# A change to a kernel

A Trainium2 kernel in raw Bass. Each change is traced through the code before it is run; then its result is given, and at the end why.

## The inputs

From the reference program:

~~~python
kernel_name = 'mk_perceiver_d2_seqx_r4_6875f8'
~~~

The reference program's inputs, by name, type and shape:

~~~text
x: float32 [2, 256, 256]
ctx_1024: float32 [2, 4096, 256]
L0_xattn_Wq: float32 [256, 512]
L0_xattn_Wk: float32 [256, 512]
L0_xattn_Wv: float32 [256, 512]
L0_xattn_Wo: float32 [512, 256]
L0_xattn_bo: float32 [256]
L0_attn_wq: float32 [256, 256]
L0_attn_wk: float32 [256, 256]
L0_attn_wv: float32 [256, 256]
L0_attn_wgq: float32 [256, 128]
L0_attn_wgk: float32 [256, 128]
L0_attn_wgv: float32 [256, 128]
L0_attn_r_out_w: float32 [128, 256]
L0_attn_gate_local_w: float32 [16, 16]
L0_attn_gate_remote_w: float32 [16, 16]
L0_attn_w_out: float32 [256, 256]
L0_ffn_gate_w: float32 [256, 8]
L0_ffn_w1: float32 [8, 256, 1024]
L0_ffn_b1: float32 [8, 1024]
L0_ffn_w2: float32 [8, 1024, 256]
L0_ffn_b2: float32 [8, 256]
L1_xattn_wq: float32 [256, 256]
L1_xattn_bq: float32 [256]
L1_xattn_wk: float32 [256, 256]
L1_xattn_bk: float32 [256]
L1_xattn_wv: float32 [256, 256]
L1_xattn_bv: float32 [256]
L1_xattn_wo: float32 [256, 256]
L1_xattn_bo: float32 [256]
L1_attn_w: float32 [256]
L1_attn_u: float32 [256]
L1_attn_mix_k: float32 [256]
L1_attn_mix_v: float32 [256]
L1_attn_mix_r: float32 [256]
L1_attn_Wk: float32 [256, 256]
L1_attn_Wv: float32 [256, 256]
L1_attn_Wr: float32 [256, 256]
L1_attn_Wo: float32 [256, 256]
L1_ffn_Wr: float32 [8, 256]
L1_ffn_W1: float32 [8, 256, 1024]
L1_ffn_W2: float32 [8, 1024, 256]
~~~

## The kernel

This version passes the check below. Parts that the changes do not touch are left out, as marked.

~~~python
import numpy as np
import concourse.bass as bass
from concourse import mybir
from contextlib import ExitStack
F32 = mybir.dt.float32
BF16 = mybir.dt.bfloat16
F32R = mybir.dt.float32r
U32 = mybir.dt.uint32
ALU = mybir.AluOpType
ACT = mybir.ActivationFunctionType
AX = mybir.AxisListType
B, S, D = 2, 256, 256
TOK = B * S
TT = TOK // 128
CTX = 4096
CHUNK = 512
NCH = CTX // CHUNK
KT = CHUNK // 128
# ... lines 19 to 23 left out
CHUNKS = UNITS * NCH
LAG = NCH + 1
STEPS = CHUNKS + LAG
HPU0, HPU1 = 4, 8
VRING = 10
PRING = 6
def unit_of(u):
    return divmod(u, 2)
def perceiver(nc, ins, out):
    ctx = ExitStack()
    with ctx:
# ... lines 35 to 39 left out
        ones = sb("ones", [128, 128])
# ... lines 41 to 50 left out
        bias = sb("bias", [128, 16])
# ... lines 52 to 54 left out
        def at(name, start, shape, dt=F32):
            return nc.alloc_sbuf_tensor_at(name, [128, *shape], dt, offset=base + 4 * start)
        arena = at("arena", 0, [20480])[:]
        q_hi, q_hh, q_lm = (at(f"q_{part}", 20480 + 4096 * n, [16, S], F32R) for n, part in enumerate(("hi", "hh", "lm")))
        c_hi, c_lo = (at(f"c_{part}", 32768 + 1024 * n, [2, CHUNK], F32R) for n, part in enumerate(("hi", "lo")))
# ... lines 60 to 66 left out
        k0 = at("k0", 0, [LAG, HPU0, CHUNK], F32R)
        v0 = at("v0", 18432, [LAG, KT, 256])
# ... lines 69 to 71 left out
        c_hi0, c_lo0 = (at(f"c_{part}0", 41984 + 1024 * n, [2, CHUNK], F32R) for n, part in enumerate(("hi", "lo")))
        ql0 = at("ql0", 48128, [2, HPU0, S], F32R)
        den0 = at("den0", 50176, [2, S])
        mx0 = at("mx0", 50688, [2, NCH, 8])
        raw0 = at("raw0", 15360, [3, 2, 512])
        oT0 = qT
        wout0 = at("wout0", 34816, [4, D])
        ef1 = at("ef1", 0, [LAG, 2, CHUNK], F32R)
        v1 = at("v1", 9216, [VRING, KT, 16, 17])
        st1 = at("st1", 20096, [4, CHUNK], F32R)
        qm1 = at("qm1", 22144, [HPU1, S], F32R)
        qs1 = at("qs1", 24192, [2, HPU1, S], F32R)
        den1 = at("den1", 28288, [2, S])
        mx1 = at("mx1", 28800, [2, NCH, 16])
        oT1 = at("oT1", 29056, [4, TOK])
        wout1 = at("wout1", 31104, [4, D])
        qT1 = at("qT1", 39936, [2, TOK])
        nat1 = at("nat1", 40960, [3, 2, 256])
        wo_nat = at("wo_nat", 42496, [2, 256])
        P1 = at("P1", 44032, [PRING, 1024])
        wo_pad = at("wo_pad", 46080, [2, 512])
        wqT1 = at("wqT1", 47104, [2, 256])
        bank = [ctx.enter_context(nc.psum_tensor(f"bank{i}", [128, 512], F32)) for i in (0, 1)]
        score = [ctx.enter_context(nc.psum_tensor(f"score{i}", [128, 1024], F32)) for i in range(2)]
# ... lines 96 to 104 left out
        set1 = phase("set1", "w w0 whl qp q wop op res bias wT wTc pad st ones")
# ... lines 106 to 127 left out
        a0 = Phase(cross_sems, {k: 0 for k in total0})
        a1 = Phase(cross_sems, total0)
        ln_counts = dict(var=1, std=1, xn=TT, tr=1, xT=2)
        ln_sems = {k: sem(f"ln_{k}") for k in ln_counts}
# ... lines 132 to 171 stand in the diff
            eng.wait_ge(stage_done, BLOCK_ENGINES * n)
# ... lines 173 to 177 left out
        NHL, NHG, HD, LAT = 16, 8, 16, 64
# ... lines 179 to 269 left out
        before = P[:, 3, 0:128]
        @program.sync
        def _(sp):
            signal_ahead(sp, "sp")
            sp.dma_start(x[:], ins["x"].rearrange("b (u p) d -> p (b u) d", p=128)).then_inc(x_in, 16)
            def cross0():
# ... lines 276 to 292 left out
                sp.dma_start(row[0:1, 0:D], ins["L0_xattn_bo"].rearrange("(a n) -> a n", a=1)).then_inc(set0["bias"], 16)
                context(1)
                for t in range(STEPS):
                    g = t - LAG + 1
# ... lines 297 to 303 stand in the diff
                        sp.dma_start(wout0[:], ins["L0_xattn_Wo"].rearrange("(k p) n -> p k n", p=128)).then_inc(set0["wo"], 16)
            def weights1():
                for n, w in enumerate(("wq", "wk", "wv")):
                    sp.dma_start(nat1[:, n, :, :], ins[f"L1_xattn_{w}"].rearrange("(o p) n -> p o n", p=128)).then_inc(set1["w"], 16)
                sp.dma_start(wo_nat[:], ins["L1_xattn_wo"].rearrange("(o p) n -> p o n", p=128)).then_inc(set1["w"], 16)
                sp.dma_start(c_in[:], ins["ctx_1024"][0, 0:CHUNK].rearrange("(k p) d -> p k d", p=128)).then_inc(a1["ctx"], 16)
# ... lines 310 to 395 left out
        def _(pool):
# ... lines 397 to 443 left out
            def cross1():
# ... lines 445 to 460 left out
                def stage_keys(g, k):
                    rows = slice(32 * k, 32 * k + 32)
                    if k == 0:
                        pool.wait_ge(a["kl"], a.n("kl", g + 1))
                    if g and k % 2 == 0:
                        pool.wait_ge(a["s"], a.n("s", 8 * (g - 1) + 4 * (k // 2) + 4))
                    for block, part in ((0, 0), (1, 0), (2, 1)):
                        pool.tensor_copy(st1[32 * block:32 * block + 32, k, :], ef1[rows, g % LAG, part, :].bitcast(F32)).then_inc(a[f"st{k}"], 16)
                        pool.wait_ge(a[f"st{k}"], a.n(f"st{k}", 48 * g + 16 * block + 16))
                queries(0)
                for g in range(CHUNKS):
                    if g % NCH == 2 and g // NCH + 1 < UNITS:
# ... lines 473 to 510 left out
        def _(act):
# ... lines 512 to 516 left out
            def layer_norm(n):
                ln = LN[n]
                act.wait_ge(ln["var"], ln.n("var", 1))
# ... lines 520 to 534 stand in the diff
                    return unit_of(u)[1]
                def queries(u, h):
                    b, half = unit_of(u)
                    rows = slice(64 * (h % 2), 64 * (h % 2) + 64)
# ... lines 539 to 542 left out
                def weights(g, h):
                    act.wait_ge(a["s"], a.n("s", 4 * g + h + 1))
                    if g:
# ... lines 546 to 548 left out
                        else:
# ... lines 550 to 562 stand in the diff
                        act.wait_ge(a["md"], a.n("md", 16 * u))
                    act.wait_ge(a["mt"], a.n("mt", u + 1))
                    act.activation(shift[0:8, :], score[1][0:8, 0:128], ACT.Copy).then_inc(a["mr"], 1)
                    act.wait_ge(a["mr"], a.n("mr", u + 1))
                    act.dma_start(ql0[64:65, u % 2, :, :].rearrange("a h q -> a (h q)").bitcast(F32), shift[0:8, :].bitcast(F32)).then_inc(a["md"], 16)
                def mixed(u):
                    b, half = unit_of(u)
                    act.wait_ge(a["av"], a.n("av", 2 * NCH * (u + 1)))
                    act.activation(oT0[:, 2 * half:2 * half + 2, S * b:S * b + S], mix[:].rearrange("p (n q) -> p n q", n=2),
                                   ACT.Copy).then_inc(a["ob"], 1)
                def sums(u):
                    act.wait_ge(a["d"], a.n("d", u + 1))
                    if u:
                        act.wait_ge(a["o"], a.n("o", u))
                    act.activation(den0[:], bank[0][:].rearrange("p (n q) -> p n q", n=2), ACT.Copy).then_inc(a["dc"], 1)
                for t in range(STEPS):
                    g = t - LAG
                    if t == 1:
                        act.wait_ge(set0["q"], 4)
                        for h in range(HPU0):
# ... lines 583 to 604 stand in the diff
            def weights1():
                for n in range(3):
                    act.wait_ge(set1["wT"], n + 1)
                    pt = score[n // 2][:, 512 * (n % 2):512 * (n % 2) + 512]
                    if n == 2:
                        act.activation(wqT1[:], pt.rearrange("p (f n) -> p f n", f=2), ACT.Copy).then_inc(set1["wTc"], 1)
                    else:
# ... lines 612 to 618 stand in the diff
                def weights(g, n):
                    index = 8 * g + n
                    act.wait_ge(a["s"], a.n("s", index + 1))
                    if index >= PRING:
                        act.wait_ge(a["av"], a.n("av", index - PRING + 1))
                    act.activation(P1[:, index % PRING, :], score[n % 2][:], ACT.Exp).then_inc(a["p"], 1)
# ... lines 625 to 636 stand in the diff
                    act.wait_ge(a["mt"], a.n("mt", u + 1))
                    act.activation(shift[0:16, :], score[1][0:16, 0:128], ACT.Copy).then_inc(a["mr"], 1)
                    act.wait_ge(a["mr"], a.n("mr", u + 1))
                    act.dma_start(qs1[96:97, u % 2, :, :].rearrange("a h q -> a (h q)").bitcast(F32), shift[0:16, :].bitcast(F32)).then_inc(a["md"], 16)
                def mixed(u):
                    b, half = unit_of(u)
                    act.wait_ge(a["av"], a.n("av", 8 * NCH * (u + 1)))
                    act.activation(oT1[:, 2 * half:2 * half + 2, S * b:S * b + S], mix[:].rearrange("p (n q) -> p n q", n=2),
                                   ACT.Copy).then_inc(a["ob"], 1)
                def sums(u):
                    act.wait_ge(a["d"], a.n("d", u + 1))
                    if u:
                        act.wait_ge(a["o"], a.n("o", u))
                    act.activation(den1[:], score[1][:, 0:512].rearrange("p (n q) -> p n q", n=2), ACT.Copy).then_inc(a["dc"], 1)
# ... lines 651 to 674 stand in the diff
                act.activation(la_gate, bank[2][:, 0:128].rearrange("p (t h) -> p t h", t=TT), ACT.Sigmoid).then_inc(la["g"], 1)
                for t in range(TT):
                    keys, quads = 128 * la_keys[t], upto_t(la_quads, t)
# ... lines 678 to 763 left out
        def _(pe):
            mm = nc.tensor.matmul
            def layer_norm(n):
                ln = LN[n]
                pe.wait_ge(ln["xn"], ln.n("xn", TT))
                for f in range(2):
# ... lines 770 to 787 stand in the diff
                return last
            def project(dst, cols_of_k, hi, lo, wk):
                (k_hi, k_lo), cols = wk, cols_of_k
                return three(dst, [(w[:, f, cols], v[:, f, :]) for f in range(2) for w, v in ((k_hi, hi), (k_hi, lo), (k_lo, hi))])
            def project_values(dst, k, hi, lo, cols):
                keys = slice(128 * k, 128 * k + 128)
# ... lines 794 to 799 left out
            def cross0():
                a = a0
                def scores(g, h):
# ... lines 803 to 809 left out
                    for k in range(KT):
                        o, keys = score[h % 2][:, S * k:S * k + S], slice(128 * k, 128 * k + 128)
# ... lines 812 to 814 left out
                def maxima(g, h):
                    u, i = divmod(g, NCH)
                    if i == 0:
                        pe.wait_ge(a["qh"], a.n("qh", 8 * u + 2 * h + 2))
# ... lines 819 to 825 stand in the diff
                    if i == 0 and n == 0:
                        clear_mix(a, u)
                    if n == 0:
                        pe.wait_ge(a["v"], a.n("v", 2 * g + 2))
                    pe.wait_ge(a["p"], a.n("p", 4 * g + 2 * n + 2))
                    for k in range(KT):
                        for j in range(2):
                            h = 2 * n + j
                            last = mm(mix[64 * j:64 * j + 64, S * n:S * n + S], v0[:, g % LAG, k, 64 * h:64 * h + 64],
                                      P[:, h, S * k:S * k + S], start=False, stop=False, skip_group_check=True, tile_position=(0, 64 * j))
                    last.then_inc(a["av"], 1)
                def keys(g, n):
# ... lines 838 to 849 stand in the diff
                def shift_row(u):
                    pe.wait_ge(a["m"], a.n("m", u + 1))
                    if u:
                        pe.wait_ge(a["p"], a.n("p", 4 * NCH * u))
                    nc.tensor.transpose(score[1][0:8, 0:128], mneg[:, 0:8], ident[:]).then_inc(a["mt"], 1)
# ... lines 855 to 861 stand in the diff
                            last = mm(dst[64 * j:64 * j + 64, S * n:S * n + S], ones[:, 0:64], sum0[:, h, S * k:S * k + S],
                                      start=(k == 0), stop=(k == 1), tile_position=(0, 64 * j))
                    last.then_inc(a["d"], 1)
                pe.wait_ge(set0["whl"], 1)
                for t in range(STEPS):
                    g = t - LAG
                    if t == 1:
                        for n in range(4):
                            for f in range(2):
                                last = mm(score[n // 2][:, 512 * (n % 2):512 * (n % 2) + 512], raw0[:, 0, f, 128 * n:128 * n + 128], xnT[:, f, :],
                                          start=(f == 0), stop=(f == 1))
# ... lines 873 to 887 stand in the diff
                    if g >= 0:
                        mixture(g, 1)
                    if t < CHUNKS:
                        if t == 0:
# ... lines 892 to 900 stand in the diff
            def output(setup, a, oT, wout, sums):
# ... lines 902 to 912 left out
            def weights1():
                pe.wait_ge(set1["w"], 64)
                for n in range(3):
                    w = (1, 2, 0)[n]
                    for f in range(2):
                        for o in range(2):
                            last = nc.tensor.transpose(score[n // 2][:, 512 * (n % 2) + 256 * f + 128 * o:512 * (n % 2) + 256 * f + 128 * o + 128],
# ... lines 920 to 926 stand in the diff
                    pe.wait_ge(set1["wTc"], 1)
                    for n in range(2):
                        for f in range(2):
                            last = mm(score[0][:, 512 * n:512 * n + 512], wqT1[:, f, 128 * n:128 * n + 128], xnT[:, f, :], start=(f == 0), stop=(f == 1))
                        last.then_inc(set1["qp"], 1)
# ... lines 932 to 955 left out
                def maxima(g, h):
# ... lines 957 to 959 left out
# ... lines 960 to 966 stand in the diff
                    if i == 0 and quad == 0:
                        clear_mix(a, u)
                    if quad == 0:
                        pe.wait_ge(a["v"], a.n("v", values1(u, i) + 2))
                    for k in range(KT):
                        index = 8 * g + 4 * quad + k
                        pe.wait_ge(a["p"], a.n("p", index + 1))
                        for j in range(4):
                            h = 8 * (u % 2) + 4 * quad + j
                            last = mm(mix[32 * j:32 * j + 17, S * quad:S * quad + S], v1[:, (NCH * (u // 2) + i) % VRING, k, h, :],
                                      P1[:, index % PRING, S * j:S * j + S], start=False, stop=False, skip_group_check=True,
                                      tile_position=(0, 32 * j))
                        last.then_inc(a["av"], 1)
# ... lines 980 to 989 stand in the diff
                def shift_row(u):
                    pe.wait_ge(a["m"], a.n("m", u + 1))
                    if u:
                        pe.wait_ge(a["p"], a.n("p", 8 * NCH * u))
                    nc.tensor.transpose(score[1][0:16, 0:128], mneg[:, 0:16], ident[:]).then_inc(a["mt"], 1)
                def sums(u):
                    pe.wait_ge(a["ob"], a.n("ob", u + 1))
                    pe.wait_ge(a["p"], a.n("p", 8 * NCH * (u + 1)))
                    pe.wait_ge(a["mr"], a.n("mr", min(u + 2, UNITS)))
                    b, half = unit_of(u)
                    for n in range(2):
                        last = mm(score[1][:, S * n:S * n + S], den_pick[:], oT1[:, 2 * half + n, S * b:S * b + S], start=True, stop=True)
                    last.then_inc(a["d"], 1)
                for t in range(STEPS):
                    g = t - LAG
                    u, i = divmod(t, NCH)
                    if t == 0:
                        pe.wait_ge(set1["whl"], 2)
# ... lines 1008 to 1042 stand in the diff
                pe.wait_ge(la["w"], 192)
                step = [0]
                def project(pairs, out=None):
# ... lines 1046 to 1048 left out
                    dst = bank[2 + n % 2][:] if out is None else out
# ... lines 1050 to 1204 left out
            def chunk_mixture():
# ... lines 1206 to 1264 left out
                for t in range(TT):
                    if t >= 2:
                        pe.wait_ge(cm["res"], cm.n("res", t - 1))
                    for e in range(E):
                        last = mm(bank[t % 2][:, 0:D], PWT[:, e, 128 * t:128 * t + 128], yS[:, e, :], start=(e == 0), stop=(e == E - 1))
# ... lines 1270 to 1277 stand in the diff
            stage_end(pe, 1)
# ... lines 1279 to 1296 left out
        def _(dve):
# ... lines 1298 to 1303 left out
            def layer_norm(n):
# ... lines 1305 to 1311 left out
                v.tensor_scalar(mv[:, :, 1], mv[:, :, 1], EPS, None, ALU.add).then_inc(ln["var"], 1)
                dve.wait_ge(ln["std"], ln.n("std", 1))
                link(v.reciprocal(rstd[:], rstd[:]))
                for t in range(TT):
                    v.tensor_scalar(xn[:, t, :], x[:, t, :], mv[:, t, 0:1], rstd[:, t:t + 1], ALU.subtract, ALU.mult).then_inc(ln["xn"], 1)
# ... lines 1317 to 1325 stand in the diff
            def divide(a, u, oT, den):
                b, half = unit_of(u)
                out = oT[:, 2 * half:2 * half + 2, S * b:S * b + S]
                dve.wait_ge(a["dc"], a.n("dc", u + 1))
# ... lines 1330 to 1333 left out
            def cross0():
                a = a0
                def reduce(g, h):
                    u, i = divmod(g, NCH)
# ... lines 1338 to 1351 stand in the diff
                                    ALU.subtract).then_inc(a["kl"], 1)
                def low_queries(u, h):
                    b, half = unit_of(u)
                    rows = slice(64 * (h % 2), 64 * (h % 2) + 64)
# ... lines 1356 to 1360 left out
                def sums(g):
                    u, i = divmod(g, NCH)
                    low, high = P[:, 3, 0:512], P[:, 3, 512:1024]
                    dve.wait_ge(a["p"], a.n("p", 4 * g + 4))
                    if i == 0:
                        if u:
                            dve.wait_ge(a["d"], a.n("d", u))
                        v.tensor_tensor(sum0[:, 3, :], low, high, ALU.add).then_inc(a["accd"], 2)
                    else:
                        dve.wait_ge(a["accd"], a.n("accd", 2 * g))
                        v.tensor_tensor(sum0[:, 3, :], sum0[:, 3, :], low, ALU.add).then_inc(a["accd"], 1)
                        dve.wait_ge(a["accd"], a.n("accd", 2 * g + 1))
# ... lines 1373 to 1379 stand in the diff
                for t in range(STEPS):
                    g = t - LAG
                    if t == 1:
# ... lines 1383 to 1402 stand in the diff
                residual(set0)
            def residual(setup):
                for n in range(TT):
                    dve.wait_ge(setup["op"], n + 1)
                    v.tensor_tensor(x[:, n, :], bank[2 + n % 2][:, 0:D], x[:, n, :], ALU.add).then_inc(setup["res"], 1)
            def cross1():
# ... lines 1409 to 1423 left out
                def low_queries(u, h):
                    b, half = unit_of(u)
                    rows = slice(32 * (h // 2), 32 * (h // 2) + 32)
# ... lines 1427 to 1429 left out
                    v.scalar_tensor_tensor(out=qs1[32:64, u % 2, h, :], in0=qT1[rows, half, S * b:S * b + S], scalar=mask_16th[rows, h:h + 1],
                                           in1=qm1[rows, h, :].bitcast(F32), op0=ALU.mult, op1=ALU.subtract).then_inc(a["ql"], 1)
                def reduce(g, h):
                    u, i = divmod(g, NCH)
# ... lines 1434 to 1440 stand in the diff
                        dve.wait_ge(a["mt"], a.n("mt", u))
                    v.tensor_reduce(mneg[:, 0:16], mx1[:, u % 2, :, :].rearrange("p c m -> p m c"), AX.X, ALU.max, negate=True).then_inc(a["m"], 1)
# ... lines 1443 to 1449 stand in the diff
                    link(divide(a, u, oT1, den1[:]))
                    for k in (2 * half, 2 * half + 1):
                        last = v.tensor_scalar(oT1[:, k, S * b:S * b + S], oT1[:, k, S * b:S * b + S], bias[:, 4 + k:5 + k], None, ALU.add)
                    last.then_inc(a["o"], 1)
                output_weights()
# ... lines 1455 to 1461 stand in the diff
                    u, i = divmod(t, NCH)
                    if t == 1:
                        for n in range(2):
                            dve.wait_ge(set1["qp"], n + 1)
                            v.tensor_scalar(qT1[:, n, :], score[0][:, 512 * n:512 * n + 512], bias[:, n:n + 1], 16 ** -0.5, ALU.add, ALU.mult).then_inc(set1["q"], 1)
                        dve.wait_ge(set1["q"], 2)
# ... lines 1468 to 1485 stand in the diff
                        low_queries(u, 2 * i - 2)
# ... lines 1487 to 1782 left out
~~~

## The check

Each version is built for the chip and then run in the instruction-level simulator with its race detector on. The run must end, and the outputs must be finite and agree with the reference within bounds. A version can fail by a data race, a semaphore race, a deadlock, NaN or inf, wrong values, a read of memory that it has not written, or a refusal by the build. The simulator fills memory that was never written with NaN and refuses most reads of bytes that still belong to an earlier tile.

## Change 1, to the kernel above

~~~diff
--- before.py
+++ after.py
@@ -132,40 +132,45 @@
         LN = [Phase(ln_sems, {k: n * total for k, total in ln_counts.items()}) for n in range(6)]
         ring = (bank[0], bank[2], bank[3])
         mix = bank[1]
-        def freed0(t, place):
-            place -= 3
-            if place < 0:
-                t, place = t - 1, place + 15
-            if t < -1:
-                return None
-            if place == 0 and t >= 17 and t % 8 == 1:
-                return "dc", (t - 17) // 8 + 1
-            if 1 <= place < 9 and 1 <= t <= CHUNKS:
-                return "red", 8 * (t - 1) + place
-            if place in (9, 10) and 0 <= t < CHUNKS:
-                return "kl", 2 * t + place - 8
-            if place in (11, 12) and 0 <= t < CHUNKS:
-                return "v", 2 * t + place - 10
-            if place in (13, 14) and t + 1 < CHUNKS:
-                return "cl", 2 * (t + 1) + place - 12
-            return freed0(t, place)
+        order0 = ["d", "t0", "t1", "m0", "m1", "m2", "m3", "k0", "m4", "m5", "m6", "m7", "k1", "v0", "v1"]
+        even1 = ["t0", "t1", "m0", "m1", "m2", "m3", "k0", "m4", "m5", "v0", "m6", "m7", "m8", "m9", "v1", "m10", "m11", "m12", "m13", "m14", "m15"]
+        last1 = ["t0", "t1", *(f"m{n}" for n in range(16)), "k0", "v0", "v1"]
+        def order_of1(t):
+            return even1 if t % NCH else last1
+        def use0(t, use):
+            kind, n = use[0], int(use[1:] or 0)
+            if kind == "d":
+                return ("dc", (t - LAG) // NCH) if t > LAG and (t - LAG) % NCH == 0 else None
+            if kind == "m":
+                return ("red", 8 * (t - 1) + n + 1) if 1 <= t <= CHUNKS else None
+            return ({"t": "cl", "k": "kl", "v": "v"}[kind], 2 * t + n + 1) if 0 <= t < CHUNKS else None
         def values1(u, i):
             return 2 * (NCH * (u // 2) + i)
-        def freed1(t, place):
-            place -= 3
-            if place < 0:
-                t, place = t - 1, place + 21
-            if t < -1:
+        def use1(t, use):
+            kind, n = use[0], int(use[1:])
+            if kind == "m":
+                return ("red", 16 * (t - 1) + n + 1) if 1 <= t <= CHUNKS else None
+            if not 0 <= t < CHUNKS:
                 return None
-            if place < 16 and 1 <= t <= CHUNKS:
-                return "red", 16 * (t - 1) + place + 1
-            if place == 16 and 0 <= t < CHUNKS:
-                return "kl", t + 1
-            if place in (17, 18) and 0 <= t < CHUNKS and t // NCH % 2 == 0:
-                return "v", values1(t // NCH, t % NCH) + place - 16
-            if place in (19, 20) and t + 1 < CHUNKS:
-                return "cl", 2 * (t + 1) + place - 18
-            return freed1(t, place)
+            if kind == "v":
+                return ("v", values1(t // NCH, t % NCH) + n + 1) if t // NCH % 2 == 0 else None
+            return ("kl", t + 1) if kind == "k" else ("cl", 2 * t + n + 1)
+        def bank_of(a, t, use):
+            return ring[order0.index(use) % 3] if a is a0 else ring[(order_of1(t).index(use) + 1) % 3]
+        def freed(a, t, use):
+            order, used = (order0, use0) if a is a0 else (order_of1(t), use1)
+            place = order.index(use) - 3
+            while True:
+                if place < 0:
+                    t -= 1
+                    if t < 0:
+                        return None
+                    order = order0 if a is a0 else order_of1(t)
+                    place += len(order)
+                before_it = used(t, order[place])
+                if before_it:
+                    return before_it
+                place -= 3
         program = ctx.enter_context(nc.Block())
         def stage_end(eng, n):
             eng.drain().then_inc(stage_done, 1)
@@ -297,7 +302,7 @@
                     if 0 <= g < CHUNKS:
                         for h in range(HPU0):
                             stage_keys(g, h)
-                    if t + 2 < CHUNKS:
+                    if 0 < t + 2 < CHUNKS:
                         context(t + 2)
                     if t == CHUNKS:
                         sp.wait_ge(a["vp"], a.n("vp", 2 * CHUNKS))
@@ -520,15 +525,15 @@
                 act.activation(rstd[:], mv[:, :, 1], ACT.Sqrt).then_inc(ln["std"], 1)
                 act.wait_ge(ln["tr"], ln.n("tr", 1))
                 act.activation(xnT[:, 0, :], bank[0][:], ACT.Copy).then_inc(ln["xT"], 1)
-            def context_high(a, dst, place, g, f):
+            def context_high(a, dst, g, f):
                 act.wait_ge(a["tr"], a.n("tr", 2 * g + f + 1))
-                act.activation(dst[:, f, :], ring[place % 3][:], ACT.Copy).then_inc(a["ch"], 1)
+                act.activation(dst[:, f, :], bank_of(a, g, f"t{f}")[:], ACT.Copy).then_inc(a["ch"], 1)
             def weights0():
                 for n, hi in enumerate((wk_hi, wv_hi)):
                     act.wait_ge(set0["w"], 48)
                     act.activation(hi, raw0[:, n + 1, :, :], ACT.Copy).then_inc(set0["w0"], 1)
                 for f in range(2):
-                    context_high(a0, c_hi0, 13 + f, 0, f)
+                    context_high(a0, c_hi0, 0, f)
             def cross0():
                 a = a0
                 def weights_of(u):
@@ -550,13 +555,13 @@
                             act.wait_ge(a["accd"], a.n("accd", 2 * g))
                     act.activation(P[:, h, :], score[h % 2][:], ACT.Exp).then_inc(a["p"], 1)
                 def keys(g, n):
-                    src = ring[(9 + n) % 3]
+                    src = bank_of(a, g, f"k{n}")
                     act.wait_ge(a["kp"], a.n("kp", 2 * g + n + 1))
                     act.activation(k0[0:64, g % LAG, 2 * n, :], src[0:64], ACT.Copy)
                     act.activation(k0[64:128, g % LAG, 2 * n + 1, :], src[64:128], ACT.Copy).then_inc(a["kh"], 1)
                 def values(g, n):
                     act.wait_ge(a["vp"], a.n("vp", 2 * g + n + 1))
-                    act.activation(v0[:, g % LAG, 2 * n:2 * n + 2, :].rearrange("p k d -> p (k d)"), ring[(11 + n) % 3][:],
+                    act.activation(v0[:, g % LAG, 2 * n:2 * n + 2, :].rearrange("p k d -> p (k d)"), bank_of(a, g, f"v{n}")[:],
                                    ACT.Copy).then_inc(a["v"], 1)
                 def shift_row(u):
                     if u:
@@ -583,22 +588,23 @@
                             queries(0, h)
                     if g > 0 and g % NCH == 0:
                         sums(g // NCH - 1)
-                    if g >= 0:
-                        for h in range(HPU0):
+                    if 0 < t < CHUNKS:
+                        for f in range(2):
+                            context_high(a, c_hi0, t, f)
+                    for h in range(HPU0):
+                        if g >= 0:
                             weights(g, h)
+                        if h == 2 and t < CHUNKS:
+                            keys(t, 0)
                     if t < CHUNKS:
-                        for n in range(2):
-                            keys(t, n)
+                        keys(t, 1)
                     if t % NCH == 0 and 0 < t <= CHUNKS:
                         shift_row(t // NCH - 1)
                     if g >= 0 and g % NCH == NCH - 1:
                         mixed(g // NCH)
                     if t < CHUNKS:
-                        for n in range(2):
-                            values(t, n)
-                    if t + 1 < CHUNKS:
-                        for f in range(2):
-                            context_high(a, c_hi0, 13 + f, t + 1, f)
+                        values(t, 0)
+                        values(t, 1)
                     if t % NCH in (2, 3, 4, 5) and t // NCH + 1 < UNITS:
                         queries(t // NCH + 1, t % NCH - 2)
                 sums(UNITS - 1)
@@ -612,7 +618,7 @@
                         hi = (wk_hi, wv_hi)[n]
                         act.activation(hi[:, :, 0:256], pt.rearrange("p (f n) -> p f n", f=2), ACT.Copy).then_inc(set1["w0"], 1)
                 for f in range(2):
-                    context_high(a1, c_hi, 19 + f, 0, f)
+                    context_high(a1, c_hi, 0, f)
             def cross1():
                 a = a1
                 act.wait_ge(set1["bias"], 16 * 21)
@@ -625,12 +631,12 @@
                 def keys(g):
                     half = unit_of(g // NCH)[1]
                     act.wait_ge(a["kp"], a.n("kp", g + 1))
-                    act.activation(ef1[:, g % LAG, 0, :], ring[16 % 3][:], ACT.Identity, bias=bias[:, 2 + half:3 + half]).then_inc(a["kh"], 1)
+                    act.activation(ef1[:, g % LAG, 0, :], bank_of(a, g, "k0")[:], ACT.Identity, bias=bias[:, 2 + half:3 + half]).then_inc(a["kh"], 1)
                 def values(u, i, n):
                     count = values1(u, i) + n + 1
                     act.wait_ge(a["vp"], a.n("vp", count))
                     act.activation(v1[:, (NCH * (u // 2) + i) % VRING, 2 * n:2 * n + 2, :, 0:16],
-                                   ring[(17 + n) % 3][:].rearrange("p (k h d) -> p k h d", k=2, h=16), ACT.Copy).then_inc(a["v"], 1)
+                                   bank_of(a, NCH * u + i, f"v{n}")[:].rearrange("p (k h d) -> p k h d", k=2, h=16), ACT.Copy).then_inc(a["v"], 1)
                 def shift_row(u):
                     if u:
                         act.wait_ge(a["md"], a.n("md", 16 * u))
@@ -651,24 +657,29 @@
                 for t in range(STEPS):
                     g = t - LAG
                     u, i = divmod(t, NCH)
-                    if g > 0 and g % NCH == 0:
-                        sums(g // NCH - 1)
-                    if g >= 0:
-                        for n in range(8):
+                    if 0 < t < CHUNKS:
+                        for f in range(2):
+                            context_high(a, c_hi, t, f)
+                    for n in range(8):
+                        if g >= 0:
+                            if n == 1 and g and g % NCH == 0:
+                                sums(g // NCH - 1)
                             weights(g, n)
-                    if t < CHUNKS:
-                        keys(t)
-                    if g >= 0 and g % NCH == NCH - 1:
-                        mixed(g // NCH)
-                    if t < CHUNKS and u % 2 == 0:
-                        values(u, i, 0)
-                    if i == 0 and 0 < t <= CHUNKS:
-                        shift_row(u - 1)
-                    if t < CHUNKS and u % 2 == 0:
-                        values(u, i, 1)
-                    if t + 1 < CHUNKS:
-                        for f in range(2):
-                            context_high(a, c_hi, 19 + f, t + 1, f)
+                        if i and t < CHUNKS:
+                            if n == 2:
+                                keys(t)
+                            if n in (3, 5) and u % 2 == 0:
+                                values(u, i, n // 2 - 1)
+                    if i == 0:
+                        if t < CHUNKS:
+                            keys(t)
+                        if g >= 0 and g % NCH == NCH - 1:
+                            mixed(g // NCH)
+                        if 0 < t <= CHUNKS:
+                            shift_row(u - 1)
+                        if t < CHUNKS and u % 2 == 0:
+                            values(u, i, 0)
+                            values(u, i, 1)
                 sums(UNITS - 1)
             def local_attention():
                 act.wait_ge(la["gt"], 2)
@@ -770,18 +781,18 @@
                     for t in range(TT):
                         last = nc.tensor.transpose(bank[f][:, 128 * t:128 * t + 128], xn[:, t, 128 * f:128 * f + 128], ident[:])
                 last.then_inc(ln["tr"], 1)
-            def turn(a, freed, place, g, f):
+            def turn(a, g, f):
                 if f == 0:
                     pe.wait_ge(a["ctx"], a.n("ctx", 16 * g + 16))
-                dst = place_free(a, freed, g - 1, place + f)
+                dst = place_free(a, g, f"t{f}")
                 for k in range(KT):
                     last = nc.tensor.transpose(dst[:, 128 * k:128 * k + 128], c_in[:, k, 128 * f:128 * f + 128], ident[:])
                 last.then_inc(a["tr"], 1)
-            def place_free(a, freed, t, place):
-                before_it = freed(t, place)
+            def place_free(a, t, use):
+                before_it = freed(a, t, use)
                 if before_it:
                     pe.wait_ge(a[before_it[0]], a.n(*before_it))
-                return ring[place % 3]
+                return bank_of(a, t, use)
             def three(dst, pairs):
                 for n, (l, r) in enumerate(pairs):
                     last = mm(dst, l, r, start=(n == 0), stop=(n == len(pairs) - 1))
@@ -819,7 +830,7 @@
                     if h % 2 == 0:
                         pe.wait_ge(a["kl"], a.n("kl", 2 * g + h // 2 + 1))
                     for q in range(2):
-                        dst = place_free(a, freed0, g + 1, 1 + 2 * h + q)
+                        dst = place_free(a, g + 1, f"m{2 * h + q}")
                         mm(dst[:], qh0[:, u % 3, h, 128 * q:128 * q + 128], k0[:, g % LAG, h, :], start=True, stop=True).then_inc(a["ms"], 1)
                 def mixture(g, n):
                     u, i = divmod(g, NCH)
@@ -838,12 +849,12 @@
                     half = unit_of(g // NCH)[1]
                     if n == 0:
                         pe.wait_ge(a["cl"], a.n("cl", 2 * g + 2))
-                    dst = place_free(a, freed0, g, 9 + n)
+                    dst = place_free(a, g, f"k{n}")
                     tile = 128 * (2 * half + n)
                     project(dst[:], slice(tile, tile + 128), c_hi0, c_lo0, (wk_hi, wk_lo)).then_inc(a["kp"], 1)
                 def values(g, n):
                     half = unit_of(g // NCH)[1]
-                    dst = place_free(a, freed0, g, 11 + n)
+                    dst = place_free(a, g, f"v{n}")
                     for k in (2 * n, 2 * n + 1):
                         last = project_values(dst[:, 256 * (k % 2):256 * (k % 2) + 256], k, c_hi0, c_lo0, slice(256 * half, 256 * half + 256))
                     last.then_inc(a["vp"], 1)
@@ -855,7 +866,7 @@
                 def sums(u):
                     pe.wait_ge(a["acc"], a.n("acc", 6 * NCH * (u + 1)))
                     pe.wait_ge(a["accd"], a.n("accd", 2 * NCH * (u + 1)))
-                    dst = place_free(a, freed0, NCH * u + 17, 0)
+                    dst = place_free(a, NCH * (u + 1) + LAG, "d")
                     for h in range(HPU0):
                         n, j = divmod(h, 2)
                         for k in range(2):
@@ -873,15 +884,19 @@
                             last.then_inc(set0["qp"], 1)
                     if g > 0 and g % NCH == 0:
                         sums(g // NCH - 1)
+                    if 0 < t < CHUNKS:
+                        turn(a, t, 0)
+                        turn(a, t, 1)
                     for h in range(HPU0):
                         if g >= 0:
                             scores(g, h)
                         if 1 <= t <= CHUNKS:
                             maxima(t - 1, h)
+                        if h == 1 and t < CHUNKS:
+                            keys(t, 0)
                     if g >= 0:
                         mixture(g, 0)
                     if t < CHUNKS:
-                        keys(t, 0)
                         keys(t, 1)
                     if t % NCH == 0 and 0 < t <= CHUNKS:
                         shift_row(t // NCH - 1)
@@ -892,9 +907,6 @@
                             pe.wait_ge(set0["whl"], 2)
                         values(t, 0)
                         values(t, 1)
-                    if t + 1 < CHUNKS:
-                        turn(a, freed0, 13, t + 1, 0)
-                        turn(a, freed0, 13, t + 1, 1)
                 pe.wait_ge(set0["wo"], 16)
                 pe.wait_ge(set0["bias"], 16)
                 output(set0, a, oT0, wout0, sums)
@@ -920,7 +932,7 @@
                                                        nat1[:, w, o, 128 * f:128 * f + 128], ident[:])
                     last.then_inc(set1["wT"], 1)
                 for f in range(2):
-                    turn(a1, freed1, 19, 0, f)
+                    turn(a1, 0, f)
             def cross1():
                 a = a1
                 def queries():
@@ -960,7 +972,7 @@
                     if h == 0:
                         pe.wait_ge(a["kh"], a.n("kh", g + 1))
                     for q in range(2):
-                        dst = place_free(a, freed1, g + 1, 2 * h + q)
+                        dst = place_free(a, g + 1, f"m{2 * h + q}")
                         mm(dst[:], qm1[:, h, 128 * q:128 * q + 128], ef1[:, g % LAG, 0, :], start=True, stop=True).then_inc(a["ms"], 1)
                 def mixture(g, quad):
                     u, i = divmod(g, NCH)
@@ -980,10 +992,10 @@
                 def keys(g):
                     half = unit_of(g // NCH)[1]
                     pe.wait_ge(a["cl"], a.n("cl", 2 * g + 2))
-                    dst = place_free(a, freed1, g, 16)
+                    dst = place_free(a, g, "k0")
                     project(dst[:], slice(128 * half, 128 * half + 128), c_hi, c_lo, (wk_hi, wk_lo)).then_inc(a["kp"], 1)
                 def values(g, n):
-                    dst = place_free(a, freed1, g, 17 + n)
+                    dst = place_free(a, g, f"v{n}")
                     for k in (2 * n, 2 * n + 1):
                         last = project_values(dst[:, 256 * (k % 2):256 * (k % 2) + 256], k, c_hi, c_lo, slice(0, 256))
                     last.then_inc(a["vp"], 1)
@@ -1008,35 +1020,42 @@
                     if t == 1:
                         queries()
                         output_weights()
-                    if g > 0 and g % NCH == 0:
-                        sums(g // NCH - 1)
+                    if t == LAG:
+                        pe.wait_ge(set1["q"], 2)
+                        pe.wait_ge(set1["wop"], 2)
+                        pe.wait_ge(set1["st"], 1)
+                        pe.wait_ge(set1["ones"], 1)
+                    if 0 < t < CHUNKS:
+                        turn(a, t, 0)
+                        turn(a, t, 1)
+                    at_end = i == 0
                     for n in range(8):
-                        if t == LAG and n == 0:
-                            pe.wait_ge(set1["q"], 2)
-                            pe.wait_ge(set1["wop"], 2)
-                            pe.wait_ge(set1["st"], 1)
-                            pe.wait_ge(set1["ones"], 1)
                         if g >= 0:
                             if n == 1 and g and g % NCH == 0:
+                                sums(g // NCH - 1)
                                 pe.wait_ge(a["dc"], a.n("dc", g // NCH))
                             scores(g, n)
                         if 1 <= t <= CHUNKS:
                             maxima(t - 1, n)
+                        if n == 1:
+                            if g > 0 and g % NCH:
+                                mixture(g - 1, 1)
+                            if t < CHUNKS and not at_end:
+                                keys(t)
+                        if n in (2, 4) and t < CHUNKS and not at_end and u % 2 == 0:
+                            values(t, n // 2 - 1)
                         if g >= 0 and n == 5:
                             mixture(g, 0)
-                    if t < CHUNKS:
-                        keys(t)
-                    if g >= 0:
-                        mixture(g, 1)
-                    if t < CHUNKS and u % 2 == 0:
-                        values(t, 0)
-                    if i == 0 and 0 < t <= CHUNKS:
-                        shift_row(u - 1)
-                    if t < CHUNKS and u % 2 == 0:
-                        values(t, 1)
-                    if t + 1 < CHUNKS:
-                        turn(a, freed1, 19, t + 1, 0)
-                        turn(a, freed1, 19, t + 1, 1)
+                    if at_end:
+                        if t < CHUNKS:
+                            keys(t)
+                        if g >= 0:
+                            mixture(g, 1)
+                        if 0 < t <= CHUNKS:
+                            shift_row(u - 1)
+                        if t < CHUNKS and u % 2 == 0:
+                            values(t, 0)
+                            values(t, 1)
                 pe.wait_ge(set1["bias"], 16 * 21)
                 output(set1, a, oT1, wout1, sums)
             def local_attention():
@@ -1270,8 +1289,8 @@
                     last.then_inc(cm["s"], 1)
             signal_ahead(pe, "pe")
             pe.wait_ge(const_ready, 1)
-            turn(a0, freed0, 13, 0, 0)
-            turn(a0, freed0, 13, 0, 1)
+            turn(a0, 0, 0)
+            turn(a0, 0, 1)
             layer_norm(0)
             pe.wait_ge(LN[0]["xT"], LN[0].n("xT", 2))
             cross0()
@@ -1317,9 +1336,9 @@
                 dve.wait_ge(ln["tr"], ln.n("tr", 1))
                 v.tensor_copy(xnT[:, 1, :], bank[1][:]).then_inc(ln["xT"], 1)
                 dve.wait_ge(ln["xT"], ln.n("xT", 2))
-            def context_low(a, hi, lo, place, g, f):
+            def context_low(a, hi, lo, g, f):
                 dve.wait_ge(a["ch"], a.n("ch", 2 * g + f + 1))
-                v.tensor_tensor(lo[:, f, :], ring[(place + f) % 3][:], hi[:, f, :].bitcast(F32), ALU.subtract).then_inc(a["cl"], 1)
+                v.tensor_tensor(lo[:, f, :], bank_of(a, g, f"t{f}")[:], hi[:, f, :].bitcast(F32), ALU.subtract).then_inc(a["cl"], 1)
             def low_weights(setup, n, lo, src, hi):
                 dve.wait_ge(setup["w0"], n + 1)
                 v.tensor_tensor(lo, src, hi.bitcast(F32), ALU.subtract).then_inc(setup["whl"], 1)
@@ -1338,14 +1357,14 @@
                     for q in range(2):
                         n = 2 * h + q
                         dve.wait_ge(a["ms"], a.n("ms", 8 * g + n + 1))
-                        v.tensor_reduce(mx0[:, u % 2, i, n:n + 1], ring[(1 + n) % 3][:], AX.X, ALU.max).then_inc(a["red"], 1)
+                        v.tensor_reduce(mx0[:, u % 2, i, n:n + 1], bank_of(a, g + 1, f"m{n}")[:], AX.X, ALU.max).then_inc(a["red"], 1)
                 def maximum(u):
                     dve.wait_ge(a["red"], a.n("red", 8 * NCH * (u + 1)))
                     if u:
                         dve.wait_ge(a["mt"], a.n("mt", u))
                     v.tensor_reduce(mneg[:, 0:8], mx0[:, u % 2, :, :].rearrange("p c m -> p m c"), AX.X, ALU.max, negate=True).then_inc(a["m"], 1)
                 def low_keys(g, n):
-                    src = ring[(9 + n) % 3]
+                    src = bank_of(a, g, f"k{n}")
                     dve.wait_ge(a["kh"], a.n("kh", 2 * g + n + 1))
                     v.tensor_tensor(k0[64:128, g % LAG, 2 * n, :], src[0:64], k0[0:64, g % LAG, 2 * n, :].bitcast(F32), ALU.subtract)
                     v.tensor_tensor(k0[0:64, g % LAG, 2 * n + 1, :], src[64:128], k0[64:128, g % LAG, 2 * n + 1, :].bitcast(F32),
@@ -1373,7 +1392,7 @@
                         v.tensor_tensor(sum0[:, 3, :], sum0[:, 3, :], high, ALU.add).then_inc(a["accd"], 1)
                 def context_of(g):
                     for f in range(2):
-                        context_low(a, c_hi0, c_lo0, 13, g, f)
+                        context_low(a, c_hi0, c_lo0, g, f)
                 low_weights(set0, 0, wk_lo, raw0[:, 1, :, :], wk_hi)
                 context_of(0)
                 low_weights(set0, 1, wv_lo, raw0[:, 2, :, :], wv_hi)
@@ -1383,20 +1402,21 @@
                         for n in range(4):
                             dve.wait_ge(set0["qp"], n + 1)
                             v.tensor_scalar(qT[:, n, :], score[n // 2][:, 512 * (n % 2):512 * (n % 2) + 512], 64 ** -0.5, None, ALU.mult).then_inc(set0["q"], 1)
-                    if 1 <= t <= CHUNKS:
-                        for h in range(HPU0):
+                    if 0 < t < CHUNKS:
+                        context_of(t)
+                    for h in range(HPU0):
+                        if 1 <= t <= CHUNKS:
                             reduce(t - 1, h)
+                        if h == 2 and t < CHUNKS:
+                            low_keys(t, 0)
                     if t % NCH == 0 and 0 < t <= CHUNKS:
                         maximum(t // NCH - 1)
                     if t < CHUNKS:
-                        low_keys(t, 0)
                         low_keys(t, 1)
                     if g > 0 and g % NCH == 0:
                         divide(a, g // NCH - 1, oT0, den0[:]).then_inc(a["o"], 1)
                     if g >= 0:
                         sums(g)
-                    if t + 1 < CHUNKS:
-                        context_of(t + 1)
                     if t % NCH in (1, 2, 3, 4) and t < CHUNKS:
                         low_queries(t // NCH, t % NCH - 1)
                 divide(a, UNITS - 1, oT0, den0[:]).then_inc(a["o"], 1)
@@ -1434,7 +1454,7 @@
                     for q in range(2):
                         n = 2 * h + q
                         dve.wait_ge(a["ms"], a.n("ms", 16 * g + n + 1))
-                        v.tensor_reduce(mx1[:, u % 2, i, n:n + 1], ring[n % 3][:], AX.X, ALU.max).then_inc(a["red"], 1)
+                        v.tensor_reduce(mx1[:, u % 2, i, n:n + 1], bank_of(a, g + 1, f"m{n}")[:], AX.X, ALU.max).then_inc(a["red"], 1)
                 def maximum(u):
                     dve.wait_ge(a["red"], a.n("red", 16 * NCH * (u + 1)))
                     if u:
@@ -1443,7 +1463,7 @@
                 def low_keys(g):
                     half = unit_of(g // NCH)[1]
                     dve.wait_ge(a["kh"], a.n("kh", g + 1))
-                    v.scalar_tensor_tensor(out=ef1[:, g % LAG, 1, :], in0=ring[16 % 3][:], scalar=bias[:, 2 + half:3 + half],
+                    v.scalar_tensor_tensor(out=ef1[:, g % LAG, 1, :], in0=bank_of(a, g, "k0")[:], scalar=bias[:, 2 + half:3 + half],
                                            in1=ef1[:, g % LAG, 0, :].bitcast(F32), op0=ALU.add, op1=ALU.subtract).then_inc(a["kl"], 1)
                 def finish(u):
                     b, half = unit_of(u)
@@ -1455,7 +1475,7 @@
                 for n, (lo, hi) in enumerate(((wk_lo, wk_hi), (wv_lo, wv_hi))):
                     low_weights(set1, n, lo[:, :, 0:256], score[0][:, 512 * n:512 * n + 512].rearrange("p (f n) -> p f n", f=2), hi[:, :, 0:256])
                 for f in range(2):
-                    context_low(a, c_hi, c_lo, 19, 0, f)
+                    context_low(a, c_hi, c_lo, 0, f)
                 dve.wait_ge(set1["bias"], 16 * 21)
                 for t in range(STEPS):
                     g = t - LAG
@@ -1468,18 +1488,20 @@
                         high_queries(0)
                         dve.wait_ge(set1["wop"], 1)
                         v.tensor_copy(wout1[:], score[1][:].rearrange("p (k n) -> p k n", k=4)).then_inc(set1["wop"], 1)
-                    if 1 <= t <= CHUNKS:
-                        for h in range(HPU1):
+                    if 0 < t < CHUNKS:
+                        for f in range(2):
+                            context_low(a, c_hi, c_lo, t, f)
+                    for h in range(HPU1):
+                        if 1 <= t <= CHUNKS:
                             reduce(t - 1, h)
+                        if i and h == 2 and t < CHUNKS:
+                            low_keys(t)
                     if i == 0 and 0 < t <= CHUNKS:
                         maximum(u - 1)
-                    if t < CHUNKS:
+                    if i == 0 and t < CHUNKS:
                         low_keys(t)
                     if g > 0 and g % NCH == 0:
                         finish(g // NCH - 1)
-                    if t + 1 < CHUNKS:
-                        for f in range(2):
-                            context_low(a, c_hi, c_lo, 19, t + 1, f)
                     if i == 0 and 0 < t < CHUNKS:
                         high_queries(u)
                     if i in (1, 2, 3, 4) and t < CHUNKS:
~~~

### Trace

1. Diff in order.
- `freed0`/`freed1` become `order0`, `even1`, `last1`, `use0`, `use1`, `bank_of`, `freed`: bank choice over `ring` and the PE wait before reuse.
- SP `0 < t + 2 < CHUNKS`.
- ACT cross0: `context_high` goes first, `keys(t, 0)` follows weight h=2.
- ACT cross1: `context_high` first; for i≠0, `keys(t)` after weight n=2 and values after n=3, 5; `sums` after weight 0.
- PE: turns first; in cross0 `keys(t, 0)`, and in cross1 for i≠0 keys and values, inside the head loop; cross1 `mixture(g-1, 1)` one step late.
- DVE: `context_low` first, `low_keys` at h=2, sources from `bank_of`.

2. Do the lists match PE issue order? In cross0 PE emits d, t0, t1, m0–m3, k0, m4–m7, k1, v0, v1, which is `order0`, 15 entries. In cross1 for i≠0: t0, t1, m0–m3, k0 (n=1), m4, m5, v0 (n=2), m6–m9, v1 (n=4), m10–m15, which is `even1`, 21 entries. For i=0 it is t0, t1, m0–m15, k0, v0, v1, `last1`, also 21. Both lengths divide by 3, so a step of 3 back stays in one bank across steps. The first turns get `ring[1]`, `ring[2]`, as 13 and 19 gave. `d` sits at place 0, `bank[0]`, which ACT `sums` reads. Unused entries return None and the search goes further back. The bank map holds.

3. Does the wait name the last reader? t is freed by `cl` (DVE subtract, itself after `ch`), k by `kl` (after `kh`), v by `v`, m by `red`, d by `dc`. For `d`, u=0 gives t=8+9=17 and dc 1. These agree.

4. Is there a cycle in cross0? At middle t, k0 on PE needs place 4, m1. ACT `keys(t,0)` follows weights(g,2), which needs s 4g+3, issued by PE at h=2 before m6. m6 (place 10) needs k0's `kl`; DVE `low_keys(t,0)` follows reduce h=2, whose m4 and m5 PE issues earlier. No loop closes. SP `context(t+2)` for t≥0 is unchanged; the unit changes only its left bound, already true.

5. Does `keys(t,0)` overwrite k0 too early in cross0? Slot t%9 equals g%9, g=t-9. It writes heads 0 and 1 only. ACT has passed s 4g+3, so scores 0, 1, 2 of g are done, and whatever was staged for heads 0 and 1 was needed by those. Heads 2 and 3 are written after all four weights. This one closes by `weights(g, 2)`'s wait.

6. c_hi overwrite: `context_high` waits `tr`, incremented by a transpose PE issues after values(t-1). The Trainium skill (the tensor engine page) says matmuls complete in program order, and a transpose is a matmul, so the earlier c_hi reads are finished.

7. Cross1 cycle check at middle t, P1 ring of 6. weights(g,2) needs av 8g-3, from `mixture(g-1,1)`, issued after n=1. scores(g,0) and (g,1) need only weights(g-1,6) and (g-1,7), whose av 8g-7 and 8g-6 come from `mixture(g-1,0)`. v0 (place 9) needs k0's `kl`, reachable after s 8g+3. m8 (place 12) needs v0's `v`, after weights(g,3), issued at n=3. m12 (place 17) needs v1, after weights(g,5), available by n=6. No cycle. Last trip t=40, g=31, i=0: `mixture(30,1)` in the loop and `mixture(31,1)` at the end, so av totals 256.

8. v1 ring of 10 with the late mixture: at t=18 values index 10 takes slot 0, last read by chunk 8. g=9, so `mixture(8,1)` is issued at n=1, before values at n=2; ACT's write waits for that `vp`. It closes by one place.

9. Does cross1 `keys(t)` overwrite ef1 while it is still read? It writes `ef1[:, g % LAG, 0, :]` with argument t, slot t%9, holding chunk g=t-9. Readers are PE maxima and DVE `low_keys`, long finished at steps t-8 and t-9, and Pool: `st1[32 * block..., k, :], ef1[rows, g % LAG, part, :]` for k=0..3. Formerly ACT came after weights(g,7), hence s 8g+8 and every stage of g. Now it comes after weights(g,2), s 8g+3, plus kp t+1, from a PE product issued after scores(g,1).

10. Which stages are implied by s 8g+3? Pool's `a.n("s", 8 * (g - 1) + 4 * (k // 2) + 4)` says staging rows k=0, 1 are released after four scores of a chunk and k=2, 3 after eight; mixture takes heads `4 * quad + j`, and 32 rows are two heads. So scores n=0..3 use k=0, 1 and n=4..7 use k=2, 3. The body of cross1 `scores` is left out. The four separate semaphores st0..st3 and the release by pairs point to a wait by pair, not for all four at n=0.

11. Concretely t=10, g=1, slot 1. Pool starts k=2 only once s reaches 8, at the end of scores of chunk 0, then makes three copies for k=2 and three for k=3, waiting after each. PE goes on with scores(1,0), (1,1), k0 of chunk 10, scores(1,2). ACT needs s 11 and kp 11 and then rewrites all 128 partitions of `ef1[:, 1, 0, :]`, rows 64..127 included, which Pool reads for k=2, 3, part 0.

12. Is another line an order from Pool to ACT here? `keys` waits only kp; PE `keys` waits `cl` and the red of m1; `mixture(g-1,1)` waits p of the earlier chunk. None carries st2 or st3 of chunk 1. DVE `low_keys`, after `kh`, likewise rewrites part 1, which Pool's third block reads.

13. The waits printed leave the Pool reads of `ef1` slot g and the ACT write of chunk t unordered for i≠0, while banks, rings and counts elsewhere hold and no cycle appears. Wrong values could follow, but the race detector would speak first. The one doubt is the unseen body of `scores`, which could wait for all stages at n=0. The forecast is a data race on `ef1`.

Verdict before the run: it fails with a data race (chance of passing: 32 in 100).

### Result

The version failed with a data race.

~~~text
RaceCondition: Single-core race (core 0)
WRITE(ef1_72) without proper synchronization with prior op READ(ef1_72) which is Pool instruction #230, but this WRITE is only synchronized with Pool instructions through #228.
Prior Instruction I-1203 :  PL TensorCopy out=[dt.float32r@st1_74_set+66560:[[2048, 32], [1, 512]]] in=[dt.float32@ef1_72_set+589824:[[9216, 32], [1, 512]]]  update:S[x_st2]+=16
Current Instruction I-3572 : ACT Activation wait:S[x_kp]>=74 out=[dt.float32r@ef1_72_set:[[9216, 128], [1, 512]]] in=[dt.float32@bank6_set:[[512, 128], [1, 512]], dt.float32@bias_set+3:[[16, 128], [1, 1]], 1, 0] func=ActivationFunctionType.Identity  update:S[x_kh]++1
~~~

## Trying a fix

Steps 9 to 12 found it. Pool #230 updates `x_st2`: block 1 of k=2, chunk 0 (589824 / 9216 = row 64, slot 0). ACT I-3572 waits `x_kp` 74, that is 64 + 10: `keys(9)`. It needs a wait for `st2` and `st3` of chunk `g - LAG`.

~~~diff
--- before.py
+++ after.py
@@ -632,4 +632,7 @@
                     half = unit_of(g // NCH)[1]
                     act.wait_ge(a["kp"], a.n("kp", g + 1))
+                    if g >= LAG:
+                        for k in (2, 3):
+                            act.wait_ge(a[f"st{k}"], a.n(f"st{k}", 48 * (g - LAG) + 48))
                     act.activation(ef1[:, g % LAG, 0, :], bank_of(a, g, "k0")[:], ACT.Identity, bias=bias[:, 2 + half:3 + half]).then_inc(a["kh"], 1)
                 def values(u, i, n):
~~~

The waits count all three copies of k=2 and k=3, so ACT, and through `kh` DVE `low_keys`, write after the reads. Pool needs only `s` up to the previous chunk there, so no cycle shows. Its later increments follow its own waits on the counted ones, so the semaphores do not race. The remaining risks are left-out Pool work between the stagings and a later fault in cross1 that this race hid; a pass is likely. Chance of passing: 84 in 100.

The patched version passed the check.

The run confirms that counting `st2` and `st3` before the ACT write removes the reported race and that no other failure shows in the simulator; the patched version was not run on a chip. The patch cures the fault and keeps the early `keys(t)`. It gives up the freedom of ACT to write before Pool has finished k=2 and k=3. That waits for k=0 and k=1 are not needed rests on Pool's own order: it stages k=0 and k=1 before k=2 and k=3 and waits after each copy, so the counts of `st2` and `st3` cover those stagings too; the passing run agrees with that. In trips with `i == 0` the waits add nothing, since `weights(g, 7)` comes first. The printed lines show no second place to mend.

## Why change 1 failed

A ring slot may be rewritten only after every reader of its old chunk, on whichever engine. Before the change `keys(t)` came after `weights(g, 7)`, so ACT's wait for s 8g+8 implied all four stagings of the slot, and DVE inherited that order through `kh`.

A chip would be exposed too: the Trainium skill's architecture page says engines run in parallel and unsynchronised access is a real hazard. Not run there.

The trace in hindsight. Steps 9, 11 and 12 decide the case, and they hold. Step 11 worked t=10, g=1; the message's pair is one chunk earlier, t=9, g=0, where `if g and k % 2 == 0` skips Pool's s wait. Step 10 inferred from Pool's release counts that the early scores do not wait for all four stagings, since the body of `scores` is left out. The message settles that doubt: k=2 is unordered. Step 5 also leaned on left-out lines for k0 staging; the patched version keeps that cross0 order unchanged, and no race was reported there.

To carry over. When a ring-slot write is moved earlier within a step, recount which semaphore value it now follows and test every reader of the slot's old chunk, staging copies on a third engine included.
